# A change to a kernel

A Trainium2 kernel in Tile. Each change is traced through the code before it is run; then its result is given, and at the end why.

## The inputs

From the reference program:

~~~python
kernel_name = 'mk_decoder_preln_d1_seqx_r8_5eba38'
~~~

The reference program's inputs, by name, type and shape:

~~~text
x: float32 [2, 256, 512]
ctx_4096: float32 [2, 512, 512]
L0_attn_norm_w: float32 [512]
L0_attn_in_proj_w: float32 [18560, 512]
L0_attn_conv_w: float32 [10240, 4]
L0_attn_conv_b: float32 [10240]
L0_attn_dt_bias: float32 [128]
L0_attn_A_log: float32 [128]
L0_attn_Dp: float32 [128]
L0_attn_gnorm_w: float32 [8192]
L0_attn_out_proj_w: float32 [512, 8192]
L0_xattn_x1_scale: float32 [1]
L0_xattn_x1_zp: float32 [1]
L0_xattn_x2_scale: float32 [1]
L0_xattn_x2_zp: float32 [1]
L0_ffn_W: float32 [512, 512]
L0_ffn_b: float32 [512]
L0_ffn_A: float32 [512, 32]
L0_ffn_Bmat: float32 [32, 512]
L0_ffn_LiMEs: float32 [8, 32]
~~~

## The kernel

This version passes the check below.

~~~python
from contextlib import ExitStack
import concourse.bass as bass
import concourse.tile as tile
from concourse import bass_isa, mybir
from concourse._compat import with_exitstack
F32 = mybir.dt.float32
AF = mybir.ActivationFunctionType
ALU = mybir.AluOpType
AX = mybir.AxisListType
PSUM = bass.MemoryType.PSUM
P = 128
NB = 2
NT = 4
T = NT * P
S = T // NB
D = 512
KD = D // P
NG = 8
GJ = 8
HD = 64
DI = NG * GJ * P
NE = 8
RANK = 32
NA = T // 2
NR = T + NB * P
WARMUP = 20
ROUND = 12582912.0
GATE0, HID0, B0, C0, DT0 = 0, 64, 128, 136, 144
def power(nc, pool, var, n, name):
    r0 = pool.tile([P, n], F32, tag="rs_r0", name=f"r0_{name}")
    ex = pool.tile([P, n], F32, tag="rs_ex", name=f"ex_{name}")
    nc.gpsimd.memset(ex[:], -0.5)
    nc.gpsimd.tensor_tensor(r0[:], var, ex[:], ALU.pow)
    return r0
def newton(engine, pool, out, r0, var, n, name):
    t0 = pool.tile([P, n], F32, tag="rs_t0", name=f"t0_{name}")
    engine.tensor_tensor(t0[:], r0[:], r0[:], ALU.mult)
    engine.tensor_tensor(t0[:], t0[:], var, ALU.mult)
    engine.tensor_scalar(t0[:], t0[:], -0.5, 1.5, ALU.mult, ALU.add)
    engine.tensor_tensor(out, r0[:], t0[:], ALU.mult)
@with_exitstack
def kernel_body(
    ctx: ExitStack,
    tc: tile.TileContext,
    x: bass.AP,
    ctx_kv: bass.AP,
    norm_w: bass.AP,
    in_w: bass.AP,
    conv_w: bass.AP,
    conv_b: bass.AP,
    dt_bias: bass.AP,
    a_log: bass.AP,
    d_skip: bass.AP,
    gnorm_w: bass.AP,
    out_w: bass.AP,
    x1_scale: bass.AP,
    x1_zp: bass.AP,
    x2_scale: bass.AP,
    x2_zp: bass.AP,
    ffn_w: bass.AP,
    ffn_b: bass.AP,
    ffn_a: bass.AP,
    ffn_bm: bass.AP,
    limes: bass.AP,
    limes_t: bass.AP,
    out: bass.AP,
):
    nc = tc.nc
    manual = {mybir.EngineType.PE, mybir.EngineType.Pool, mybir.EngineType.DVE, mybir.EngineType.Activation}
    ctx.enter_context(tc.manual_schedule(engines=manual))
    const = ctx.enter_context(tc.tile_pool(name="const", bufs=1))
    wpool = ctx.enter_context(tc.tile_pool(name="weights", bufs=4))
    small = ctx.enter_context(tc.tile_pool(name="small", bufs=2))
    acc = const.tile([P, NT, D], F32, name="acc")
    nc.scalar.preload_act_table_set("natural_log_exp_and_others")
    for t in range(NT):
        nc.sync.dma_start(out=acc[:, t, :], in_=x[t * P : (t + 1) * P, :])
    ones = const.tile([P, P], F32, name="ones")
    ramp = const.tile([P, P], F32, name="ramp")
    ident = const.tile([P, P], F32, name="ident")
    nw = const.tile([P, KD], F32, name="nw")
    nc.sync.dma_start(out=nw[:], in_=norm_w)
    dtb = const.tile([P, 1], F32, name="dtb")
    alog = const.tile([P, 1], F32, name="alog")
    cw = const.tile([P, 80, 4], F32, name="cw")
    cb = const.tile([P, 80], F32, name="cb")
    ncw = const.tile([P, NG, 4], F32, name="ncw")
    gw = const.tile([P, NG * GJ], F32, name="gw")
    dsk = const.tile([P, NG * GJ], F32, name="dsk")
    sc = const.tile([P, 4], F32, name="sc")
    rsc = const.tile([P, 4], F32, name="rsc")
    hT = const.tile([P, KD, T], F32, name="hT")
    dt = const.tile([P, NT, P], F32, name="dt")
    dram = ctx.enter_context(tc.tile_pool(name="scratch", bufs=1, space=bass.MemoryType.DRAM))
    decays = dram.tile([P, NR], F32, name="decays")
    kvq = dram.tile([NB * 2, P, 2, D], F32, name="kvq")
    main = ctx.enter_context(ExitStack())
    ps_y = main.enter_context(tc.tile_pool(name="ps_y", bufs=1, space=PSUM))
    ps_misc = main.enter_context(tc.tile_pool(name="ps_misc", bufs=1, space=PSUM))
    ps_seed = main.enter_context(tc.tile_pool(name="ps_seed", bufs=1, space=PSUM))
    ps_out = main.enter_context(tc.tile_pool(name="ps_out", bufs=1, space=PSUM))
    pool = main.enter_context(tc.tile_pool(name="main", bufs=2))
    proj = ctx.enter_context(ExitStack())
    ps_proj = proj.enter_context(tc.tile_pool(name="ps_proj", bufs=2, space=PSUM))
    seed = ps_seed.tile([P, T], F32, tag="seed", name="seed")
    nc.vector.memset(ones[:], 1.0)
    nc.vector.tensor_tensor_scan(ramp[:], ones[:], ones[:], 0.0, ALU.mult, ALU.add)
    rowno = ps_misc.tile([P, P], F32, tag="misc", name="rowno")
    nc.tensor.matmul(rowno[:], ramp[0:1, :], ones[0:1, :], start=True, stop=True)
    nc.vector.tensor_tensor(ident[:], rowno[:], ramp[:], ALU.is_equal)
    warmup = ps_out.tile([P, P], F32, tag="po", name="warmup")
    for n in range(WARMUP):
        nc.tensor.matmul(warmup[:], ones[:], ones[:], start=True, stop=True)
    with ExitStack() as first:
        pro = first.enter_context(tc.tile_pool(name="pro", bufs=1))
        wdt = pool.tile([P, KD, P], F32, tag="conv", name="wdt")
        nc.sync.dma_start(out=wdt[:], in_=in_w[DT0])
        for to, of in ((dtb, dt_bias.rearrange("(h o) -> h o", o=1)), (alog, a_log.rearrange("(h o) -> h o", o=1))):
            nc.sync.dma_start(out=to[:], in_=of)
        mv = small.tile([P, NT, 2], F32, name="mv", bufs=1)
        for t in range(NT):
            st = pro.tile([P, 6], F32, tag="st", name=f"st_{t}", bufs=2)
            nc.vector.bn_stats(st[:], acc[:, t, :])
            nc.vector.bn_aggr(mv[:, t, :], st[:])
        both = pro.tile([P, NT], F32, name="both")
        nc.vector.tensor_scalar(both[:], mv[:, :, 1], 1.0 + 1e-5, 1e-10, ALU.mult, ALU.add)
        rboth = pro.tile([P, NT], F32, name="rboth")
        r0 = pro.tile([P, NT], F32, name="r0_both")
        nc.scalar.activation(r0[:], both[:], AF.Ln)
        nc.scalar.activation(r0[:], r0[:], AF.Exp, scale=-0.5)
        newton(nc.vector, small, rboth[:], r0, both[:], NT, "both")
        xh = [wpool.tile([P, 2, D], F32, tag="w", name=f"xh_{n}") for n in range(2)]
        pts = []
        for b in range(NB):
            for t in range(2):
                tt = 2 * b + t
                nc.vector.tensor_scalar(
                    xh[b][:, t, :], acc[:, tt, :], mv[:, tt, 0:1], rboth[:, tt : tt + 1], ALU.subtract, ALU.mult
                )
            if b == 0:
                halves = [
                    ps.tile([P, 2, S], F32, tag=tag, name=f"pt_0_{tag}")[:]
                    for ps, tag in ((ps_misc, "misc"), (ps_y, "py"))
                ]
            else:
                halves = [
                    ps_proj.tile([P, 2, S], F32, tag=tag, name=f"pt_1_{tag}")[:] for tag in "xy"
                ]
            pts.append(halves)
            for k in range(KD):
                for t in range(2):
                    nc.tensor.transpose(
                        halves[k // 2][:, k % 2, t * P : (t + 1) * P], xh[b][:, t, k * P : (k + 1) * P], ident[:]
                    )
        pdt = ps_out.tile([P, T], F32, tag="po", name="pdt")
        for b in range(NB):
            batch = slice(b * S, (b + 1) * S)
            nc.vector.tensor_tensor(
                hT[:, 0:2, batch], pts[b][0], nw[:, 0:2].unsqueeze(2).to_broadcast([P, 2, S]), ALU.mult
            )
            for k in range(2, KD):
                nc.scalar.mul(hT[:, k, batch], pts[b][1][:, k - 2, :], nw[:, k : k + 1])
            for k in range(KD):
                nc.tensor.matmul(pdt[:, batch], wdt[:, k, :], hT[:, k, batch], start=(k == 0), stop=(k == KD - 1))
        nega = pro.tile([P, 1], F32, name="nega")
        nc.scalar.activation(nega[:], alog[:], AF.Exp)
        nc.vector.tensor_scalar(nega[:], nega[:], -1.0, None, ALU.mult)
        soft0, soft1, soft2 = (
            wpool.tile([P, 4 * T], F32, tag="wo", name=f"soft_{n}", bufs=3) for n in range(3)
        )
        e, v, u, lg = (soft0[:, n * T : (n + 1) * T] for n in range(4))
        within, dth, across = soft1[:, 0:T], soft1[:, T : 2 * T], soft2[:, 0 : NB * P]
        nc.scalar.activation(e, pdt[:], AF.Abs, bias=dtb[:])
        nc.scalar.activation(e, e, AF.Exp, scale=-1.0)
        nc.vector.tensor_scalar(v, pdt[:], dtb[:], 0.0, ALU.add, ALU.max)
        nc.vector.tensor_scalar(u, e, 1.0, None, ALU.add)
        nc.scalar.activation(lg, u, AF.Ln)
        nc.vector.scalar_tensor_tensor(u, u, 1.0, e, ALU.subtract, ALU.subtract)
        nc.vector.tensor_tensor(v, v, u, ALU.subtract)
        nc.vector.tensor_tensor(dth, v, lg, ALU.add)
        nc.scalar.activation(within, dth, AF.Exp, scale=nega[:])
        zeros = pro.tile([P, P], F32, name="zeros")
        nc.gpsimd.memset(zeros[:], 0.0)
        for b in range(NB):
            nc.vector.tensor_tensor_scan(
                across[:, b * P : (b + 1) * P],
                within[:, (2 * b + 1) * P : (2 * b + 2) * P],
                zeros[:],
                1.0,
                ALU.mult,
                ALU.add,
            )
        nc.vector.memset(within.rearrange("h (t i) -> h t i", i=P)[:, :, 0:1], 0.0)
        nc.sync.dma_start(out=decays[:, T:NR], in_=across)
        nc.sync.dma_start(out=decays[:, 0:T], in_=within)
    def dt_by_tokens():
        ptd = ps_y.tile([P, NT, P], F32, tag="py", name="ptd")
        for t in range(NT):
            nc.tensor.transpose(ptd[:, t, :], dth[:, t * P : (t + 1) * P], ident[:])
        nc.vector.tensor_copy(dt[:], ptd[:])
    res = {}
    def residual(n):
        if n == 0:
            res["var"] = small.tile([P, NT], F32, name="vare", bufs=1)
            nc.vector.tensor_scalar(res["var"][:], mv[:, :, 1], 1e-5, None, ALU.add)
            res["r0"] = power(nc, small, res["var"][:], NT, "l0")
        elif n == 1:
            res["rstd"] = small.tile([P, NT], F32, name="rstd_l0", bufs=1)
            newton(nc.gpsimd, small, res["rstd"][:], res["r0"], res["var"][:], NT, "l0")
        else:
            t = n - 2
            x1 = pool.tile([P, D], F32, tag="conv", name=f"x1_{t}")
            nc.vector.tensor_scalar(
                x1[:], acc[:, t, :], mv[:, t, 0:1], res["rstd"][:, t : t + 1], ALU.subtract, ALU.mult
            )
            nc.gpsimd.tensor_tensor(acc[:, t, :], acc[:, t, :], x1[:], ALU.add)
    def quantise(n):
        b, m = divmod(n, 2)
        w = wpool.tile([P, 2, D], F32, tag="w", name=f"kvin_{n}")
        nc.sync.dma_start(
            out=w[:], in_=ctx_kv[b, 2 * m * P : (2 * m + 2) * P].rearrange("(k p) n -> p k n", p=P)
        )
        yield
        nc.scalar.activation(w[:], w[:], AF.Relu, bias=sc[:, 3:4], scale=rsc[:, 2:3])
        yield
        nc.vector.tensor_scalar(w[:], w[:], 255.0, ROUND, ALU.min, ALU.add)
        nc.vector.tensor_scalar(w[:], w[:], ROUND, sc[:, 3:4], ALU.subtract, ALU.subtract)
        nc.sync.dma_start(out=kvq[n], in_=w[:])
        yield
    loads = []
    lo, hi = slice(0, KD // 2), slice(KD // 2, KD)
    h00, h10, h11 = hT[:, lo, 0:S], hT[:, hi, 0:S], hT[:, hi, S:T]
    h01 = hT[:, lo, S:T]
    hs = const.tile([P, 4, KD // 2, S], F32, name="hs")
    t1, t2, t3, t4 = (hs[:, n] for n in range(4))
    def sum_inputs():
        nc.gpsimd.tensor_tensor(t1, h00, h01, ALU.subtract)
        nc.gpsimd.tensor_tensor(t2, h11, t1, ALU.add)
        nc.gpsimd.tensor_tensor(t3, h11, h01, ALU.subtract)
        nc.gpsimd.tensor_tensor(t4, t2, h10, ALU.subtract)
    def project(pp, w):
        for k in range(KD):
            nc.tensor.matmul(pp, w[:, k, :], hT[:, k, :], start=(k == 0), stop=(k == KD - 1))
    def multiply(out, w, h, clear=False):
        for k in range(KD // 2):
            nc.tensor.matmul(out, w[:, k, :], h[:, k, :], start=clear and k == 0, stop=(k == KD // 2 - 1), skip_group_check=True)
    def by_batch(ap):
        return ap.rearrange("p (b s) -> p b s", b=NB)
    class Conv:
        def __init__(self, dst, pvs, w, c, name):
            self.dst, self.w = dst, w
            self.a = pool.tile([P, T], F32, tag="conv", name=f"conv_{name}")
            av, n = by_batch(self.a[:]), NB // len(pvs)
            self.parts = [(av[:, i * n : (i + 1) * n], pv) for i, pv in enumerate(pvs)]
            for a, pv in self.parts:
                nc.scalar.activation(a, pv, AF.Identity, bias=cb[:, c : c + 1], scale=w[:, 3:4])
        def finish(self):
            for d in range(1, 4):
                for a, pv in self.parts:
                    nc.vector.scalar_tensor_tensor(
                        a[:, :, d:], pv[:, :, : S - d], self.w[:, 3 - d : 4 - d], a[:, :, d:], ALU.mult, ALU.add
                    )
            nc.scalar.activation(self.dst, self.a[:], AF.Silu)
    class Tile:
        def __init__(self, c):
            self.c, self.name, self.plain = c, f"{c}", c <= GJ
            self.rows = HID0 + c, GATE0 + c
            self.lT, self.mT = [], []
    class State:
        def __init__(self, g):
            self.g, self.name, self.plain = g, f"bc_{g}", g <= 1
            self.rows = B0 + g, C0 + g
    def load(z):
        z.w = wpool.tile([P, 2, KD, P], F32, tag="w", name=f"w_{z.name}")
        for n, r in enumerate(z.rows):
            nc.sync.dma_start(out=z.w[:, n], in_=in_w[r])
        if isinstance(z, Tile):
            z.dec = load_decays(z.c)
    def sum_weights(z):
        if not z.plain:
            a11, a12, a21, a22 = (z.w[:, r, h, :] for r in range(2) for h in (lo, hi))
            s = pool.tile([P, 3, KD // 2, P], F32, tag="ws", name=f"ws_{z.name}")
            s1, s2, s4 = (s[:, n] for n in range(3))
            s3 = a21
            nc.gpsimd.tensor_tensor(s1, a21, a22, ALU.add)
            nc.gpsimd.tensor_tensor(s2, s1, a11, ALU.add)
            nc.gpsimd.tensor_tensor(s3, a21, a11, ALU.add)
            nc.gpsimd.tensor_tensor(s4, s2, a12, ALU.add)
            z.a11, z.a12, z.a22, z.s1, z.s2, z.s3, z.s4 = a11, a12, a22, s1, s2, s3, s4
    def begin(z):
        if isinstance(z, State) and z.plain:
            c = ps_out.tile([P, T], F32, tag="po", name=f"c_{z.g}")
            if z.g == 0:
                b = ps_misc.tile([P, T], F32, tag="misc", name="b_0")
            else:
                b = ps_proj.tile([P, T], F32, tag="x", name=f"b_{z.g}")
            z.xy = b[:], c[:]
        else:
            z.xy = [ps_proj.tile([P, T], F32, tag=n, name=f"{n}_{z.name}")[:] for n in "xy"]
        if z.plain:
            for n in range(2):
                project(z.xy[n], z.w[:, n])
            return
        z.h0, z.h1, z.g0, z.all = (z.xy[n][:, half] for n in range(2) for half in (slice(0, S), slice(S, T)))
        multiply(z.g0, z.s3, t3, clear=True)
        multiply(z.all, z.s2, t2)
        multiply(z.h0, z.a11, h00, clear=True)
        multiply(z.h1, z.s1, t1)
    def copy_first(z):
        if not z.plain:
            z.first = pool.tile([P, 2, S], F32, tag="first", name=f"first_{z.name}", bufs=1)
            nc.scalar.copy(z.first[:, 1], z.g0)
            nc.scalar.copy(z.first[:, 0], z.h0)
    def sum_begun(z):
        if not z.plain:
            z.g1 = pool.tile([P, S], F32, tag="g1", name=f"g1_{z.name}")[:]
            u = pool.tile([P, S], F32, tag="u", name=f"u_{z.name}", bufs=1)
            nc.vector.tensor_tensor(u[:], z.all, z.first[:, 0], ALU.subtract)
            nc.vector.tensor_tensor(z.h1, z.h1, u[:], ALU.subtract)
            nc.vector.tensor_tensor(z.g1, z.h1, z.first[:, 1], ALU.add)
            nc.vector.tensor_tensor(z.g0, z.g0, u[:], ALU.subtract)
    def complete(z):
        if not z.plain:
            multiply(z.h0, z.a12, h10)
            multiply(z.h1, z.s4, h11)
            multiply(z.g0, z.a22, t4)
    def start_conv(z):
        if isinstance(z, Tile):
            z.hid = pool.tile([P, T], F32, tag="hid", name=f"hid_{z.c}", bufs=3)
            z.convs = [Conv(z.hid[:], [by_batch(z.xy[0])], cw[:, z.c], z.c, f"h_{z.c}")]
            return
        g = z.g
        z.sT = [pool.tile([P, T], F32, tag=f"{n}T", name=f"{n}T_{g}", bufs=1) for n in "bc"]
        z.convs = [Conv(z.sT[0][:], [by_batch(z.xy[0])], cw[:, 64 + g], 64 + g, f"b_{g}")]
        if z.plain:
            pvs, w = [by_batch(z.xy[1])], cw[:, 72 + g]
        else:
            pvs, w = [a.unsqueeze(1) for a in (z.g0, z.g1)], ncw[:, g]
        z.convs.append(Conv(z.sT[1][:], pvs, w, 72 + g, f"c_{g}"))
    def gates(z, half):
        if half == 0:
            z.gate = pool.tile([P, T], F32, tag="gate", name=f"gate_{z.c}", bufs=3)
        cols = slice(half * S, (half + 1) * S)
        if not z.plain:
            nc.scalar.activation(z.gate[:, cols], (z.g0, z.g1)[half], AF.Silu, scale=-1.0)
        elif half == 0:
            nc.scalar.activation(z.gate[:], z.xy[1], AF.Silu)
    def inside(g, bT, cT):
        pcb = ps_misc.tile([P, NT, P], F32, tag="misc", name=f"pcb_{g}")
        for t in range(NT):
            tok = slice(t * P, (t + 1) * P)
            nc.tensor.matmul(pcb[:, t, :], bT[:, tok], cT[:, tok], start=True, stop=True)
        inner = pool.tile([P, NT + NB, P], F32, tag="inner", name=f"inner_{g}")
        nc.scalar.copy(inner[:, 0:NT, :], pcb[:])
        return inner
    def between(g, bT, cT, inner, bank):
        ps, tag = bank
        pcr = ps.tile([P, NB, P], F32, tag=tag, name=f"pcr_{g}")
        for b in range(NB):
            tok0 = slice(b * S, b * S + P)
            tok1 = slice(b * S + P, (b + 1) * S)
            nc.tensor.matmul(pcr[:, b, :], bT[:, tok0], cT[:, tok1], start=True, stop=True)
        nc.scalar.copy(inner[:, NT : NT + NB, :], pcr[:])
    def load_decays(c):
        decs = []
        for n in range(2):
            dec = pool.tile([P, NR], F32, tag="dec", name=f"dec_{c}_{n}", bufs=5)
            loads.append(
                nc.sync.dma_start(out=dec[:], in_=decays[2 * c + n].partition_broadcast(P))
            )
            decs.append(dec)
        return decs
    def by_tokens(z, bank):
        c = z.c
        ps, tag = ((ps_misc, "misc"), (ps_y, "py"))[bank]
        pht = ps.tile([P, NT, 2, HD], F32, tag=tag, name=f"pht_{c}")
        for t in range(NT):
            nc.tensor.transpose(
                pht[:, t].rearrange("p h d -> p (h d)"), z.hid[:, t * P : (t + 1) * P], ident[:]
            )
        z.hc = pool.tile([P, NT, 2, HD], F32, tag="hc", name=f"hc_{c}", bufs=2)
        for t in range(NT):
            for n in range(2):
                h = 2 * c + n
                nc.scalar.mul(z.hc[:, t, n], pht[:, t, n], dt[:, t, h : h + 1])
    def decayed(z, n):
        dec = z.dec[n]
        lT = pool.tile([P, NT + NB, P], F32, tag="lT", name=f"lT_{z.c}_{n}", bufs=3)
        nc.vector.tensor_tensor_scan(
            lT[:, 0:NT, :].rearrange("p t i -> p (t i)"), dec[:, 0:T], seed[:], 0.0, ALU.mult, ALU.add
        )
        nc.vector.tensor_tensor_scan(
            lT[:, 0:NT, :].rearrange("p t i -> p (t i)"), dec[:, 0:T], seed[:], 0.0, ALU.mult, ALU.add
        )
        for b in range(NB):
            nc.scalar.mul(lT[:, NT + b, :], dec[:, T + b * P : T + (b + 1) * P], lT[:, 2 * b, P - 1 : P])
        z.lT.append(lT)
    def weighted(z, n, inner):
        m = pool.tile([P, NT + NB, P], F32, tag="mT", name=f"mT_{z.c}_{n}", bufs=6)
        nc.gpsimd.tensor_tensor(m[:], z.lT[n][:], inner[:], ALU.mult)
        z.mT.append(m)
    def heads(z):
        ps, tag = ((ps_y, "py"), (ps_misc, "misc"))[z.c % 2]
        z.py = ps.tile([P, T], F32, tag=tag, name=f"py_{z.c}")
        for b in range(NB):
            t, x = 2 * b, NT + b
            for s, part in enumerate((slice(t, x + 1, x - t), slice(t + 1, t + 2))):
                for n in range(2):
                    nc.tensor.matmul(
                        z.py[n * HD : (n + 1) * HD, b * S + s * P : (b + 1) * S],
                        z.hc[:, 2 * b + s, n, :],
                        z.mT[n][:, part, :],
                        start=(s == 0),
                        stop=(s == 1),
                    )
    def gated(z, sqsum, yw):
        c, hid, gate, py = z.c, z.hid, z.gate, z.py
        y = pool.tile([P, T], F32, tag="y", name=f"y_{c}", bufs=1)
        nc.vector.scalar_tensor_tensor(
            py[:], hid[:], dsk[:, c : c + 1], py[:], ALU.mult, ALU.add
        )
        nc.vector.tensor_tensor(y[:], py[:], gate[:], ALU.mult)
        if c % GJ == 0:
            nc.scalar.activation(sqsum[:], y[:], AF.Square)
        else:
            sq = pool.tile([P, T], F32, tag="sq", name=f"sq_{c}", bufs=1)
            nc.scalar.activation(sq[:], y[:], AF.Square)
            nc.gpsimd.tensor_tensor(sqsum[:], sqsum[:], sq[:], ALU.add)
        nc.scalar.mul(yw, y[:], gw[:, c : c + 1])
    def norm(o):
        g = o.g
        pss = ps_y.tile([P, NT, P], F32, tag="py", name=f"pss_{g}")
        for t in range(NT):
            nc.tensor.transpose(pss[:, t, :], o.sqsum[:, t * P : (t + 1) * P], ident[:])
        var = small.tile([P, NT], F32, tag="var", name=f"var_{g}")
        nc.vector.tensor_reduce(var[:], pss[:], AX.X, ALU.add)
        nc.vector.tensor_scalar(var[:], var[:], 1.0 / (GJ * P), 1e-5, ALU.mult, ALU.add)
        o.rstd = small.tile([P, NT], F32, tag="rstd", name=f"rstd_{g}")
        newton(nc.gpsimd, small, o.rstd[:], power(nc, small, var[:], NT, f"g{g}"), var[:], NT, f"g{g}")
    class Out:
        def __init__(self, g):
            self.g, self.plain = g, g == NG - 1
            self.yw, self.wo, self.s1, self.t1, self.banks = [], [], [], [], []
    def new_yw(o):
        o.yw.append(pool.tile([P, 2, T], F32, tag="yw", name=f"yw_{o.g}_{len(o.yw)}", bufs=8))
    def left(o, r, h):
        return [w[:, h, r * S : (r + 1) * S] for w in o.yw]
    def right(o, h, n):
        cols = slice(n * (D // 2), (n + 1) * (D // 2))
        return [w[:, i, h, cols] for w in o.wo for i in range(2)]
    def load_wo(o):
        for m in range(2):
            w = wpool.tile([P, 2, 2, D], F32, tag="wo", name=f"wo_{o.g}_{m}", bufs=3)
            r0 = (o.g * GJ + 4 * m) * P
            nc.sync.dma_start(
                out=w[:], in_=out_w[r0 : r0 + 4 * P].rearrange("(i h p) o -> p i h o", p=P, h=2)
            )
            o.wo.append(w)
    def sum_s1s3(o, k):
        w = o.yw[k]
        s1 = pool.tile([P, S], F32, tag="s1", name=f"s1_{o.g}_{k}", bufs=5)
        nc.gpsimd.tensor_tensor(s1[:], w[:, 0, S:T], w[:, 1, S:T], ALU.add)
        nc.gpsimd.tensor_tensor(w[:, 0, S:T], w[:, 0, 0:S], w[:, 0, S:T], ALU.subtract)
        o.s1.append(s1[:])
    def sum_s2(o, k):
        w = o.yw[k]
        nc.gpsimd.tensor_tensor(w[:, 0, 0:S], o.s1[k], w[:, 0, 0:S], ALU.subtract)
    def sum_s4(o, k):
        w = o.yw[k]
        nc.gpsimd.tensor_tensor(w[:, 1, 0:S], w[:, 1, 0:S], w[:, 0, 0:S], ALU.subtract)
    def sum_t1(o, m):
        w = o.wo[m]
        t1 = pool.tile([P, 2, S], F32, tag="t1", name=f"t1_{o.g}_{m}")
        nc.gpsimd.tensor_tensor(t1[:], w[:, :, 0, S:D], w[:, :, 0, 0:S], ALU.subtract)
        o.t1.append(t1)
    def sum_t2(o, m):
        w = o.wo[m]
        nc.gpsimd.tensor_tensor(w[:, :, 0, 0:S], w[:, :, 1, S:D], o.t1[m][:], ALU.subtract)
    def sum_t3(o, m):
        w = o.wo[m]
        nc.gpsimd.tensor_tensor(w[:, :, 0, S:D], w[:, :, 1, S:D], w[:, :, 0, S:D], ALU.subtract)
    def sum_t4(o, m):
        w = o.wo[m]
        nc.gpsimd.tensor_tensor(w[:, :, 1, 0:S], w[:, :, 0, 0:S], w[:, :, 1, 0:S], ALU.subtract)
    usual_sums = {
        -4: [(sum_s1s3, 0)],
        -2: [(sum_s1s3, 1)],
        0: [(sum_s1s3, 2)],
        2: [(sum_s1s3, 3), (sum_t1, 0), (sum_t1, 1)],
        3: [(sum_s2, 0), (sum_s2, 1), (sum_s2, 2), (sum_s2, 3), (sum_t2, 0), (sum_t2, 1)],
        4: [(sum_t3, 0), (sum_t3, 1)],
        5: [(sum_s4, 0), (sum_s4, 1), (sum_s4, 2), (sum_s4, 3)],
        6: [(sum_t4, 0), (sum_t4, 1)],
    }
    last_sums = {n + (n >= 4): of for n, of in usual_sums.items()}
    turns_of_sums = [usual_sums] * (NG - 2) + [last_sums]
    def block(o, lhs, rhs, name, split):
        o.po = ps_out.tile([P, 2, S], F32, tag="po", name=f"{name}_{o.g}")
        for t in range(2):
            if t == split:
                yield
            for k in range(GJ // 2):
                nc.tensor.matmul(
                    o.po[:, t, :], lhs[k][:, t * P : (t + 1) * P], rhs[k], start=(k == 0), stop=(k == GJ // 2 - 1)
                )
    def add_block(o, r, n):
        cols = slice(n * (D // 2), (n + 1) * (D // 2))
        for t in range(2):
            tt = 2 * r + t
            nc.vector.scalar_tensor_tensor(
                acc[:, tt, cols], o.po[:, t, :], o.rstd[:, tt : tt + 1], acc[:, tt, cols], ALU.mult, ALU.add
            )
    def seventh(o, m, split):
        sub, add = ALU.subtract, ALU.add
        early = o.g == NG - 2
        split = 1 if split else None
        if m == 0:
            yield from block(o, left(o, 0, 0), right(o, 0, 0), "m1", split)
            o.u = pool.tile([P, 2, S], F32, tag="ou", name=f"ou_{o.g}", bufs=1)
            nc.scalar.copy(o.u[:], o.po[:])
        elif m == 1:
            yield from block(o, left(o, 0, 1), right(o, 1, 0), "m2", split)
            nc.vector.tensor_tensor(o.po[:], o.po[:], o.u[:], add)
            ends_of.append(lambda: add_block(o, 0, 0))
        elif m == 2:
            yield from block(o, left(o, 0, 0), right(o, 0, 0), "m6", split)
            nc.vector.tensor_tensor(o.u[:], o.po[:], o.u[:], add)
            if early:
                nc.vector.tensor_tensor(o.u4[:], o.u4[:], o.u[:], add)
        elif m == 3:
            yield from block(o, o.s1, [t[:, i] for t in o.t1 for i in range(2)], "m5", split)
            o.u4 = pool.tile([P, 2, S], F32, tag="ou4", name=f"ou4_{o.g}", bufs=1)
            if early:
                nc.scalar.copy(o.u4[:], o.po[:])
            else:
                nc.vector.tensor_tensor(o.u4[:], o.po[:], o.u[:], add)
        elif m == 4:
            yield from block(o, left(o, 1, 0), right(o, 0, 1), "m7", split)
            nc.vector.tensor_tensor(o.u[:], o.po[:], o.u[:], add)
            nc.vector.tensor_tensor(o.po[:], o.po[:], o.u4[:], add)
            add_block(o, 1, 1)
        elif m == 5:
            yield from block(o, left(o, 0, 1), right(o, 1, 1), "m3", split)
            nc.vector.tensor_tensor(o.po[:], o.po[:], o.u4[:], add)
            add_block(o, 0, 1)
        else:
            yield from block(o, left(o, 1, 1), right(o, 1, 0), "m4", split)
            nc.vector.tensor_tensor(o.po[:], o.u[:], o.po[:], sub)
            add_block(o, 1, 0)
    def project_out(o, t, tiles):
        for j in tiles:
            nc.tensor.matmul(
                o.banks[t],
                o.yw[j // 2][:, j % 2, t * P : (t + 1) * P],
                o.wo[j // 4][:, j // 2 % 2, j % 2, :],
                start=(j == 0),
                stop=(j == GJ - 1),
            )
    def add_out(o, t):
        nc.vector.scalar_tensor_tensor(
            acc[:, t, :], o.banks[t], o.rstd[:, t : t + 1], acc[:, t, :], ALU.mult, ALU.add
        )
    last = main.enter_context(tc.tile_pool(name="last", bufs=1))
    fa = last.tile([P, KD, RANK], F32, name="fa")
    lim = last.tile([NE, RANK], F32, name="lim")
    limT = last.tile([RANK, NE], F32, name="limT")
    fb8 = last.tile([P, NE], F32, name="fb8")
    s12 = last.tile([P, 1], F32, name="s12")
    mzp = last.tile([P, 1], F32, name="mzp")
    mhalf = last.tile([P, 1], F32, name="mhalf")
    warm = last.tile([P, 1], F32, name="warm")
    kv, ends = [], {}
    def load_small():
        for n, to in enumerate((gw,)):
            nc.sync.dma_start(out=to[:], in_=gnorm_w)
        for half in range(2):
            nc.sync.dma_start(
                out=dsk[half * HD : (half + 1) * HD, :], in_=d_skip[half].partition_broadcast(HD)
            )
        for n, a in enumerate((x1_scale, x1_zp, x2_scale, x2_zp)):
            nc.sync.dma_start(out=sc[:, n : n + 1], in_=a.partition_broadcast(P))
        nc.sync.dma_start(out=fa[:], in_=ffn_a.rearrange("(k p) r -> p k r", p=P))
        nc.sync.dma_start(out=lim[:], in_=limes)
        nc.sync.dma_start(out=limT[:], in_=limes_t)
        nc.sync.dma_start(out=fb8[:], in_=ffn_b[0:NE].partition_broadcast(P))
    def scales():
        nc.vector.tensor_scalar(ncw[:], cw[:, 72:80], -1.0, None, ALU.mult)
        nc.vector.reciprocal(rsc[:, 0:1], sc[:, 0:1])
        nc.vector.reciprocal(rsc[:, 2:3], sc[:, 2:3])
        nc.vector.tensor_tensor(s12[:], sc[:, 0:1], sc[:, 2:3], ALU.mult)
        nc.gpsimd.memset(mhalf[:], -0.5)
    def load_last():
        fbm = pool.tile([P, D], F32, tag="cT", name="fbm", bufs=1)
        ends["fbm"] = fbm
        nc.sync.dma_start(out=fbm[0:RANK, :], in_=ffn_bm)
        nc.sync.dma_start(out=fbm[RANK : RANK + 1, :], in_=ffn_b.rearrange("(o d) -> o d", o=1))
        for n in range(2 * NB):
            w = wpool.tile([P, 2, D], F32, tag="w", name=f"kv_{n}")
            nc.sync.dma_start(out=w[:], in_=kvq[n])
            kv.append(w)
        ends["wf"] = wpool.tile([P, KD, D], F32, tag="wo", name="wf", bufs=3)
        nc.sync.dma_start(out=ends["wf"][:], in_=ffn_w.rearrange("(k p) o -> p k o", p=P))
    class Rows:
        def __init__(self, t):
            self.t, self.acc = t, acc[:, t, :]
        def stats(self, name):
            t = self.t
            st = small.tile([P, 6], F32, tag="t_st", name=f"st_{name}_{t}")
            nc.vector.bn_stats(st[:], self.acc)
            self.mv = small.tile([P, 2], F32, tag="t_mv", name=f"mv_{name}_{t}", bufs=4)
            nc.vector.bn_aggr(self.mv[:], st[:])
            self.var = small.tile([P, 1], F32, tag="t_var", name=f"var_{name}_{t}", bufs=4)
            nc.vector.tensor_scalar(self.var[:], self.mv[:, 1:2], 1e-5, None, ALU.add)
            self.r0 = small.tile([P, 1], F32, tag="t_r0", name=f"r0_{name}_{t}", bufs=4)
            nc.gpsimd.tensor_tensor(self.r0[:], self.var[:], mhalf[:], ALU.pow)
        def scaled(self, name, scale):
            t = self.t
            t0 = small.tile([P, 1], F32, tag="t_t0", name=f"t0_{name}_{t}")
            nc.vector.scalar_tensor_tensor(t0[:], self.r0[:], self.r0[:], self.var[:], ALU.mult, ALU.mult)
            nc.vector.tensor_scalar(t0[:], t0[:], -0.5, 1.5, ALU.mult, ALU.add)
            r = small.tile([P, 1], F32, tag="t_r", name=f"r_{name}_{t}")
            if scale is None:
                nc.vector.tensor_tensor(r[:], self.r0[:], t0[:], ALU.mult)
            else:
                nc.vector.scalar_tensor_tensor(r[:], self.r0[:], t0[:], scale, ALU.mult, ALU.mult)
            self.x = pool.tile([P, D], F32, tag="hid", name=f"x_{name}_{t}", bufs=3)
            nc.vector.tensor_scalar(self.x[:], self.acc, self.mv[:, 0:1], r[:], ALU.subtract, ALU.mult)
        def quantise(self):
            x = self.x
            nc.scalar.activation(x[:], x[:], AF.Relu, bias=sc[:, 1:2])
            nc.vector.tensor_scalar(x[:], x[:], 255.0, ROUND, ALU.min, ALU.add)
            nc.vector.tensor_scalar(x[:], x[:], ROUND, sc[:, 1:2], ALU.subtract, ALU.subtract)
        def transpose(self, name, tag, bufs):
            ps, bank = ((ps_misc, "misc"), (ps_y, "py"))[self.t % 2]
            self.pt = ps.tile([P, KD, P], F32, tag=bank, name=f"pt_{name}_{self.t}")
            for k in range(KD):
                nc.tensor.transpose(self.pt[:, k, :], self.x[:, k * P : (k + 1) * P], ident[:])
            self.xT = pool.tile([P, KD, P], F32, tag=tag, name=f"xT_{name}_{self.t}", bufs=bufs)
            nc.scalar.copy(self.xT[:], self.pt[:])
        def product(self, bank, of, stop=True, ks=range(KD)):
            for k in ks:
                nc.tensor.matmul(bank, self.xT[:, k, :], of(k), start=(k == 0), stop=(stop and k == KD - 1))
    rows = [Rows(t) for t in range(NT)]
    def bank(name):
        return ends["ps"].tile([P, T], F32, tag="bank", name=name)[:]
    def context(t):
        rows[t].pq = bank(f"pq_{t}")
        rows[t].product(rows[t].pq, lambda k: kv[2 * (t // 2) + k // 2][:, k % 2, :])
    def add_context(t):
        nc.vector.scalar_tensor_tensor(acc[:, t, :], rows[t].pq, s12[:], acc[:, t, :], ALU.mult, ALU.add)
    sel = last.tile([P, 2, NB, NE], F32, name="sel")
    def odd(ap):
        return ap.rearrange("p (a two) -> p a two", two=2)[:, :, 1]
    def begin_select():
        ends["pa"] = ps_seed.tile([P, 2, NB, NE], F32, tag="seed", name="pa")
        ends["zT"] = pool.tile([P, T], F32, tag="sqsum", name="zT", bufs=1)
        ends["zp"] = pool.tile([P, T], F32, tag="bT", name="zp", bufs=1)
        nc.gpsimd.memset(ends["zp"][RANK : RANK + 1, :], 1.0)
    def select(t):
        xT, pa, zT, wf = rows[t].xT, ends["pa"], ends["zT"], ends["wf"]
        pz = ps_out.tile([RANK, P], F32, tag="po", name=f"pz_{t}")
        tok = slice(t * P, (t + 1) * P)
        for k in range(KD):
            nc.tensor.matmul(pz[:], fa[:, k, :], xT[:, k, :], start=(k == 0), stop=(k == KD - 1))
        nc.scalar.copy(zT[0:RANK, tok], pz[:])
        b, half = divmod(t, 2)
        part = slice(half * HD, (half + 1) * HD)
        for k in range(KD):
            nc.tensor.matmul(
                pa[part, 0, b, :], odd(xT[:, k, :]), wf[:, k, 0:NE], start=(k == 0), stop=(k == KD - 1)
            )
    def select_delta(t):
        b, half = divmod(t, 2)
        part = slice(half * HD, (half + 1) * HD)
        tok = slice(t * P, (t + 1) * P)
        nc.tensor.matmul(
            ends["pa"][part, 1, b, :], odd(ends["zT"][0:RANK, tok]), limT[:], start=True, stop=True
        )
    def feed_forward(t, ks=range(KD)):
        if ks[0] == 0:
            rows[t].pf = bank(f"pf_{t}")
        rows[t].product(rows[t].pf, lambda k: ends["wf"][:, k, :], stop=False, ks=ks)
    def weights_of_experts():
        pa = ends["pa"]
        nc.vector.tensor_tensor(
            sel[:, 0], pa[:, 0], fb8[:].unsqueeze(1).to_broadcast([P, NB, NE]), ALU.add
        )
        nc.vector.tensor_copy(sel[:, 1], pa[:, 1])
        mx = last.tile([P, 2], F32, name="mx")
        nc.vector.tensor_reduce(mx[:], sel[:], AX.XY, ALU.max, apply_absolute_value=True)
        mall = last.tile([P, 2], F32, name="mall")
        nc.gpsimd.partition_all_reduce(mall[:], mx[:], P, bass_isa.ReduceOp.max)
        nc.vector.tensor_scalar(mall[:], mall[:], 1e-6, None, ALU.max)
        nc.vector.reciprocal(mall[:], mall[:])
        lo = last.tile([P, NB, NE], F32, name="lo")
        nc.vector.tensor_scalar(lo[:], sel[:, 0], mall[:, 0:1], None, ALU.mult)
        nc.vector.scalar_tensor_tensor(lo[:], sel[:, 1], mall[:, 1:2], lo[:], ALU.mult, ALU.add)
        def each(ap):
            return ap.unsqueeze(2).to_broadcast([P, NB, NE])
        red = last.tile([P, NB], F32, name="red")
        nc.vector.tensor_reduce(red[:], lo[:], AX.X, ALU.max)
        nc.vector.tensor_tensor(lo[:], lo[:], each(red[:]), ALU.subtract)
        nc.scalar.activation(lo[:], lo[:], AF.Exp, scale=0.5)
        nc.vector.tensor_reduce(red[:], lo[:], AX.X, ALU.add)
        nc.vector.reciprocal(red[:], red[:])
        nc.vector.tensor_tensor(lo[:], lo[:], each(red[:]), ALU.mult)
        top = last.tile([P, NB, NE], F32, name="top")
        for b in range(NB):
            nc.vector.max(top[:, b, :], lo[:, b, :])
        mk = last.tile([P, NB, NE], F32, name="mk")
        nc.vector.tensor_tensor(mk[:], lo[:], each(top[:, :, 1]), ALU.subtract)
        nc.scalar.activation(mk[:], mk[:], AF.Exp, scale=-2.0)
        nc.vector.tensor_scalar(mk[:], mk[:], 1.0, None, ALU.add)
        nc.vector.reciprocal(mk[:], mk[:])
        nc.vector.tensor_tensor(lo[:], lo[:], mk[:], ALU.mult)
        nc.vector.tensor_reduce(red[:], lo[:], AX.X, ALU.add)
        nc.vector.tensor_scalar(red[:], red[:], 1e-9, None, ALU.add)
        nc.vector.reciprocal(red[:], red[:])
        nc.vector.tensor_tensor(lo[:], lo[:], each(red[:]), ALU.mult)
        return lo
    def experts(lo):
        zT, zp, fbm = (ends[n] for n in ("zT", "zp", "fbm"))
        pwT = ps_misc.tile([NE, NA], F32, tag="misc", name="pwT")
        for b in range(NB):
            nc.tensor.matmul(pwT[:, b * P : (b + 1) * P], lo[:, b, :], ident[:], start=True, stop=True)
        feed_forward(3, range(1, 2))
        wT = last.tile([NE, NA], F32, name="wT")
        nc.vector.tensor_copy(wT[:], pwT[:])
        pmx = ps_y.tile([RANK, NA], F32, tag="py", name="pmx")
        nc.tensor.matmul(pmx[:], lim[:], wT[:], start=True, stop=True)
        feed_forward(3, range(2, KD))
        nc.vector.scalar_tensor_tensor(
            zp[0:RANK, :].rearrange("r (a two) -> r a two", two=2),
            zT[0:RANK, :].rearrange("r (a two) -> r a two", two=2),
            0.5,
            pmx[:].unsqueeze(2).to_broadcast([RANK, NA, 2]),
            ALU.mult,
            ALU.mult,
        )
        for t in range(NT):
            pf = rows[t].pf
            nc.tensor.matmul(pf, zp[0 : RANK + 1, t * P : (t + 1) * P], fbm[0 : RANK + 1, :], start=False, stop=True)
        for t in range(NT):
            pf = rows[t].pf
            out_t = pool.tile([P, D], F32, tag="lT", name=f"out_{t}", bufs=3)
            nc.vector.tensor_tensor(out_t[:], acc[:, t, :], pf, ALU.add)
            nc.sync.dma_start(out=out[t * P : (t + 1) * P, :], in_=out_t[:])
    outs = [Out(g) for g in range(NG)]
    ends_of = []
    def finish(pair):
        for z in pair:
            heads(z)
        for z in pair:
            g, j = divmod(z.c, GJ)
            o = outs[g]
            if j == 0:
                o.sqsum = pool.tile([P, T], F32, tag="sqsum", name=f"sqsum_{g}", bufs=1)
            if j % 2 == 0:
                new_yw(o)
            gated(z, o.sqsum, o.yw[-1][:, j % 2, :])
    GT = GJ + 1
    BC = GJ // 2
    order = []
    for g in range(NG):
        for q in range(GT):
            if q != BC:
                order.append((g, q, Tile(g * GJ + q - (q > BC))))
            elif g + 1 < NG:
                order.append((g, q, State(g + 1)))
    order += [(NG, q, None) for q in range(2)]
    usual = {1: (0, 0), 2: (1, 1), 4: (2, 0), 5: (3, 0), 6: (4, 0), 7: (5, 0), 8: (6, 1)}
    turns = [usual] * (NG - 2) + [{1: (0, 0), 2: (1, 0), 3: (3, 0), 5: (2, 0), 6: (4, 0), 7: (5, 0), 8: (6, 0)}]
    going = []
    inner = {}
    last_o = outs[NG - 1]
    def products_of_state(g, q):
        if g < NG and q == GT - 2:
            inner[g] = inside(g, *state.sT)
        if g < NG and q == GT - 1:
            between(g, *state.sT, inner[g], (ps_misc, "misc"))
    pair = []
    sum_inputs()
    load(order[0][2])
    state = State(0)
    load(state)
    nc.sync.dma_start(out=cw[:], in_=conv_w)
    nc.sync.dma_start(out=cb[:], in_=conv_b)
    load_small()
    for s, (g, q, z) in enumerate(order):
        z1, z2 = (order[s - n][2] if s >= n else None for n in (1, 2))
        tile1 = isinstance(z1, Tile)
        c = g * GJ + q - (q > BC) if q != BC or g == NG else None
        if z:
            begin(z)
        if order[min(s + 1, len(order) - 1)][2]:
            load(order[s + 1][2])
            sum_weights(order[s + 1][2])
        while ends_of:
            ends_of.pop()()
        n, part = divmod(s - GJ, GT)
        if 0 <= n < 2 * NB and part <= 2:
            if part == 0:
                part_of_context = quantise(n)
            next(part_of_context)
        if z1:
            start_conv(z1)
        if tile1:
            gates(z1, 0)
        if z:
            copy_first(z)
        if g > 0:
            products_of_state(g + 1, q)
        if tile1 and s > 1:
            decayed(z1, 0)
            weighted(z1, 0, inner[z1.c // GJ])
        if s == 1:
            state.convs[1].finish()
        if z1:
            if tile1:
                gates(z1, 1)
            z1.convs[0].finish()
        if q == 2 and 0 < g < NG:
            norm(outs[g - 1])
        if z:
            sum_begun(z)
        if z1 and not tile1:
            z1.convs[1].finish()
            state = z1
        for o, turn in ((outs[g] if g < NG else None, q - GT), (outs[g - 1], q)):
            if o and 0 <= o.g <= g and not o.plain:
                for stage, n in turns_of_sums[o.g].get(turn, ()):
                    stage(o, n)
        if tile1 and s > 1:
            decayed(z1, 1)
            weighted(z1, 1, inner[z1.c // GJ])
        if s == 1:
            inner[0] = inside(0, *state.sT)
            between(0, *state.sT, inner[0], (ps_y, "py"))
            nc.vector.tensor_copy(
                seed[:].rearrange("p (t i) -> p t i", t=NT), ident[:].unsqueeze(1).to_broadcast([P, NT, P])
            )
            for n in range(2):
                decayed(z1, n)
            for n in range(2):
                weighted(z1, n, inner[0])
        if g == 0:
            products_of_state(1, q)
        if g == NG and q == 0 or 0 < g < NG and q == 1:
            with tc.issue_after(loads[7].ins):
                load_wo(outs[g - 1])
        for n in (1, 2):
            turn = q + (n - 1) * GT
            if 0 <= g - n < NG - 1 and turn in turns[g - n]:
                going.append(seventh(outs[g - n], *turns[g - n][turn]))
        if going and next(going[0], True):
            going.pop()
        if g == NG and q == 0:
            proj.close()
            ends["ps"] = main.enter_context(tc.tile_pool(name="ps_tail", bufs=4, space=PSUM))
            last_o.banks.append(ps_out.tile([P, T], F32, tag="po", name="po_0")[:])
            project_out(last_o, 0, range(6))
        elif g == NG:
            last_o.banks += [bank(f"po_{t}") for t in range(1, NT)]
            project_out(last_o, 1, range(6))
            project_out(last_o, 2, range(2))
        if s == 0:
            begin(state)
            start_conv(state)
            state.convs[0].finish()
            dt_by_tokens()
        if isinstance(z2, Tile):
            pair.append(z2)
        done = len(pair) == 2 or len(pair) == 1 and q < 2 and g > 0
        if done:
            finish(pair)
            pair = []
        if z:
            complete(z)
        if tile1:
            by_tokens(z1, int(done))
        if 2 <= s < 2 + 2 + NT:
            residual(s - 2)
        if s == 1:
            scales()
        if isinstance(z, Tile) and z.c == NG * GJ - 1:
            load_last()
    project_out(last_o, 0, range(6, 7))
    project_out(last_o, 2, range(2, 6))
    norm(last_o)
    project_out(last_o, 0, range(7, GJ))
    add_out(last_o, 0)
    rows[0].stats("l1")
    project_out(last_o, 1, range(6, GJ))
    add_out(last_o, 1)
    rows[1].stats("l1")
    for t in range(2):
        rows[t].scaled("l1", rsc[:, 0:1])
    for t in range(2):
        rows[t].quantise()
    project_out(last_o, 2, range(6, GJ))
    add_out(last_o, 2)
    rows[2].stats("l1")
    project_out(last_o, 3, range(GJ))
    add_out(last_o, 3)
    rows[3].stats("l1")
    for t in range(2):
        rows[t].transpose("l1", "hc", 2)
    for t in range(2, NT):
        rows[t].scaled("l1", rsc[:, 0:1])
    for t in range(2, NT):
        rows[t].quantise()
    context(0)
    add_context(0)
    rows[0].stats("l2")
    context(1)
    add_context(1)
    rows[1].stats("l2")
    begin_select()
    for t in range(2):
        rows[t].scaled("l2", None)
    for t in range(2, NT):
        rows[t].transpose("l1", "hc", 2)
    context(2)
    add_context(2)
    rows[2].stats("l2")
    rows[2].scaled("l2", None)
    for t in range(2):
        rows[t].transpose("l2", "dec", 5)
    context(3)
    nc.scalar.activation(warm[:], rows[1].mv[:, 1:2], AF.Exp, scale=-1.0)
    add_context(3)
    rows[3].stats("l2")
    rows[3].scaled("l2", None)
    for t in range(2):
        select(t)
    feed_forward(0)
    for t in range(2):
        select_delta(t)
    for t in range(2, NT):
        rows[t].transpose("l2", "dec", 5)
    feed_forward(1, range(2))
    for t in range(2, NT):
        select(t)
    for t in range(2, NT):
        select_delta(t)
    lo = weights_of_experts()
    feed_forward(1, range(2, KD))
    feed_forward(2)
    feed_forward(3, range(1))
    experts(lo)
def kernel(**inputs):
    import numpy as np
    import concourse.bacc as bacc
    from concourse.bass_utils import run_bass_kernel_spmd
    a = {k: np.asarray(v) for k, v in inputs.items()}
    by_channel = {
        "norm_w": a["L0_attn_norm_w"].reshape(-1, P).T,
        "conv_w": a["L0_attn_conv_w"].reshape(-1, P, 4).transpose(1, 0, 2),
        "conv_b": a["L0_attn_conv_b"].reshape(-1, P).T,
        "gnorm_w": a["L0_attn_gnorm_w"].reshape(-1, P).T,
    }
    operands = [
        ("x", a["x"].reshape(T, D)),
        ("ctx_kv", a["ctx_4096"]),
        ("norm_w", by_channel["norm_w"]),
        ("in_w", a["L0_attn_in_proj_w"].reshape(-1, P, KD, P).transpose(0, 3, 2, 1)),
        ("conv_w", by_channel["conv_w"]),
        ("conv_b", by_channel["conv_b"]),
        ("dt_bias", a["L0_attn_dt_bias"]),
        ("a_log", a["L0_attn_A_log"]),
        ("d_skip", a["L0_attn_Dp"].reshape(-1, 2).T),
        ("gnorm_w", by_channel["gnorm_w"]),
        ("out_w", a["L0_attn_out_proj_w"].T),
        ("x1_scale", a["L0_xattn_x1_scale"]),
        ("x1_zp", a["L0_xattn_x1_zp"]),
        ("x2_scale", a["L0_xattn_x2_scale"]),
        ("x2_zp", a["L0_xattn_x2_zp"]),
        ("ffn_w", a["L0_ffn_W"].T),
        ("ffn_b", a["L0_ffn_b"]),
        ("ffn_a", a["L0_ffn_A"]),
        ("ffn_bm", a["L0_ffn_Bmat"]),
        ("limes", a["L0_ffn_LiMEs"]),
        ("limes_t", a["L0_ffn_LiMEs"].T),
    ]
    nc = bacc.Bacc("TRN2", target_bir_lowering=False, num_devices=1)
    arrays, args = {}, []
    for name, v in operands:
        v = np.ascontiguousarray(v)
        arrays[f"in_{name}"] = v
        args.append(
            nc.dram_tensor(f"in_{name}", v.shape, mybir.dt.from_np(v.dtype), kind="ExternalInput").ap()
        )
    args.append(nc.dram_tensor("out_0", (T, D), F32, kind="ExternalOutput").ap())
    with tile.TileContext(nc) as tc:
        kernel_body(tc, *args)
    r = run_bass_kernel_spmd(nc, [arrays], core_ids=[0])
    return r.results[0]["out_0"].reshape(NB, S, D)
~~~

## The check

Each version is built for the chip and then run in the instruction-level simulator with its race detector on. The run must end, and the outputs must be finite and agree with the reference within bounds. A version can fail by a data race, a semaphore race, a deadlock, NaN or inf, wrong values, a read of memory that it has not written, or a refusal by the build. The simulator fills memory that was never written with NaN and refuses most reads of bytes that still belong to an earlier tile. Tile gives a tile its slot at its first write; tiles of one tag take their slots in the order in which the code first writes them, while other ready work may be reordered; a deadlock over slots is found when the kernel is built.

## Change 1, to the kernel above

~~~diff
--- before.py
+++ after.py
@@ -378,6 +378,9 @@
             nc.tensor.transpose(
                 pht[:, t].rearrange("p h d -> p (h d)"), z.hid[:, t * P : (t + 1) * P], ident[:]
             )
+        z.pht = pht
+    def times_dt(z):
+        c, pht = z.c, z.pht
         z.hc = pool.tile([P, NT, 2, HD], F32, tag="hc", name=f"hc_{c}", bufs=2)
         for t in range(NT):
             for n in range(2):
@@ -386,9 +389,6 @@
     def decayed(z, n):
         dec = z.dec[n]
         lT = pool.tile([P, NT + NB, P], F32, tag="lT", name=f"lT_{z.c}_{n}", bufs=3)
-        nc.vector.tensor_tensor_scan(
-            lT[:, 0:NT, :].rearrange("p t i -> p (t i)"), dec[:, 0:T], seed[:], 0.0, ALU.mult, ALU.add
-        )
         nc.vector.tensor_tensor_scan(
             lT[:, 0:NT, :].rearrange("p t i -> p (t i)"), dec[:, 0:T], seed[:], 0.0, ALU.mult, ALU.add
         )
@@ -813,6 +813,8 @@
         if tile1 and s > 1:
             decayed(z1, 0)
             weighted(z1, 0, inner[z1.c // GJ])
+        if isinstance(z2, Tile):
+            times_dt(z2)
         if s == 1:
             state.convs[1].finish()
         if z1:
~~~

### Trace

1. The hunks, in order.
 - `by_tokens`: ends after the four PE transposes into `pht` (tag "misc" in `ps_misc` or "py" in `ps_y`, each bufs=1) and stores `z.pht`. The eight ACT `nc.scalar.mul` into `hc` (tag "hc", bufs=2) become `times_dt(z)`.
 - `decayed`: one of two identical DVE scans into `lT[:, 0:NT]` is removed.
 - Main loop: `times_dt(z2)` is called after `decayed(z1, 0)`/`weighted(z1, 0, ...)`, one trip after the transposes.

2. Removed scan. Is any value lost? Both scans read `dec[:, 0:T]` and `seed[:]`, start from 0.0, and overwrite the same slice; neither reads `lT`. The remaining scan writes all 512 columns before `nc.scalar.mul(lT[:, NT + b, :], ...)` reads `lT[:, 2 * b, P - 1 : P]`. Closed.

3. Names. Is `z.pht` set before `times_dt`? The tile that is z1 at trip s is z2 at s+1. At s=1, `by_tokens(z1, ...)` runs for order[0]; at s=2, `times_dt(z2)` uses it. `c` and `pht` are both bound, and `dt` is written by `dt_by_tokens()` at s=0. The mul is ACT reading PSUM and writing SBUF, which the Trainium skill's PSUM page allows. Closed.

4. `hc` slots. `finish(pair)` comes later in the trip than `times_dt(z2)`, so `heads` finds `z.hc`. A pair holds at most two tiles, and "hc" has 2 slots; the next `times_dt` follows the previous pair's `heads`. Closed.

5. `pht` slots. It now lives from the end of trip s to the middle of trip s+1. Which other "misc" or "py" tile is first written between? `heads` in `finish` precedes `by_tokens` in trip s, and its trip s+1 call follows `times_dt`. `norm` (py, q=2) also follows `times_dt`. What precedes it is:
 `if g > 0: products_of_state(g + 1, q)`
 which calls `inside` at q=7 and `between(..., (ps_misc, "misc"))` at q=8; both write "misc". For g=0 the call stands after `decayed(z1, 1)`, hence after `times_dt`.

6. Bank choice by hand: `by_tokens(z1, int(done))`, 0 is misc, 1 is py. For g=0..6, s = 9g+q.
 - First trips: s=1, `pair` is empty, done False, `pht_0` in misc; s=2 times it before any other misc write. s=2 gives misc again; s=3 completes a pair and gives py.
 - Group 0, s=6 and s=7: misc; the state products at s=7 and s=8 come after `times_dt`. No conflict.
 - Group 1, s=14 (q=5): z2=order[12], the pair completes and is emptied; z1=order[13] is State(2), so there is no `by_tokens`.
 - s=15 (q=6): z2=order[13] is State(2), so `pair` stays empty and done is False. z1=order[14] is Tile c=12, so `pht_12` takes the only "misc" slot.
 - s=16 (q=7, g=1): `products_of_state(2, 7)` calls `inside(2, ...)`, whose `pcb_2` needs "misc". `times_dt` for c=12 is still below.

7. Can the slot be freed early? `pht_12` is released only after all its accessors, including the eight muls of `times_dt`. `manual` lists PE and Activation, so their order is the written one. On ACT, `nc.scalar.copy(inner[:, 0:NT, :], pcb[:])` stands before those muls. So the PE matmul into `pcb_2` waits for `pht_12`'s release; the ACT copy waits for that matmul; the muls sit behind the copy. The cycle is closed, on every schedule.

8. Could the old contents be overwritten instead? Slot assignment waits for release, so no race or stale read occurs; the wait never ends.

9. Remaining places. At s=17 (q=8), `pht_13` from s=16 is again in misc (done False, one tile in the pair), and `pcr_2` needs misc before its muls: a second instance. For g=7, `products_of_state(8, q)` does nothing. Last trips: s=71 and s=72 call `times_dt` for the last tiles, with no state products. Those close.

10. Weighing: the scan removal and the new names are sound. The certain fault is the slot cycle on "misc", first at s=16 between `pht_12` and `pcb_2`. The forecast is a deadlock found when the kernel is built.

Verdict before the run: it deadlocks (chance of passing: 3 in 100).

### Result

The version deadlocked.

~~~text
DeadlockException: Deadlock detected!
Tile wo_1_1_1919 (needed by I-1920, InstDMACopy from kernel.py::455) is waiting for a slot of tag 'wo' of pool 'weights' (bufs=3); all of that tag's slots are held by wo_0_0_1001, wo_0_1_1003, wo_1_0_1917.
Tile dec_15_1_1554 (needed by I-1555, InstDMACopy from kernel.py::369) is waiting for a slot of tag 'dec' of pool 'main' (bufs=5); all of that tag's slots are held by dec_13_0_1358, dec_13_1_1360, dec_14_0_1473, dec_14_1_1475, dec_15_0_1552.
Tile w_17_1761 (needed by I-1762, InstDMACopy from kernel.py::276) is waiting for a slot of tag 'w' of pool 'weights' (bufs=4); all of that tag's slots are held by kvin_1_1656, w_14_1470, w_15_1549, w_16_1644.
Tile pcb_2_1569 (needed by I-1570, InstMatmult from kernel.py::352) is waiting for a slot of tag 'misc' of pool 'ps_misc' (bufs=1); all of that tag's slots are held by pht_12_1534.
If the tiles on a line above must be live at the same time, raise bufs= for their tag or give some of them another tag.
  line 996, in kernel: with tile.TileContext(nc) as tc:
~~~

## Trying a fix

Steps 5 to 7 found this fault: line 352 is the matmul in `inside`, whose `pcb_2_1569` needs the one "misc" slot that `pht_12_1534` holds. The "wo", "dec" and "w" lines are loads stalled behind it. `times_dt(z2)` must precede `products_of_state(g + 1, q)`; step 9's `pht_13` needs the same.

~~~diff
--- before.py
+++ after.py
@@ -809,4 +809,6 @@
         if z:
             copy_first(z)
+        if isinstance(z2, Tile):
+            times_dt(z2)
         if g > 0:
             products_of_state(g + 1, q)
@@ -814,6 +816,4 @@
             decayed(z1, 0)
             weighted(z1, 0, inner[z1.c // GJ])
-        if isinstance(z2, Tile):
-            times_dt(z2)
         if s == 1:
             state.convs[1].finish()
~~~

The eight muls now stand on ACT before the copies out of `pcb` and `pcr`, so each `pht` is released before "misc" is needed again. Nothing between `by_tokens` and the new place writes "misc" or "py". Two "hc" slots still suffice, because the heads of a finished pair precede the next `times_dt`. No tile or byte is added. The remaining risk is another slot wait hidden by this one, which the recount did not find. Chance of passing: 95 in 100.

The patched version passed the check.

The run confirms that the build finds no slot cycle and that the check passes with one scan in `decayed`; the patched version was not run on a chip. The patch cures the fault for the check and keeps both parts of the change. It gives up only the place of the muls behind `decayed(z1, 0)`. "`times_dt(z2)` must precede" does not fix which call is moved: by the code, the state products could instead be moved after `times_dt(z2)`, as they stand in group 0; no run tried that. That the load lines are "stalled behind it" is likely, but no run isolated it.

## Why change 1 failed

A slot of a bufs=1 tag is freed only after every reader of its tile, so no reader may stand, on an engine kept in written order, behind an instruction that needs the next tile of that tag. With more slots the same holds of the later tile that must take the reader's slot. The rule comes from `bufs=1`, the `manual` engines and the build's refusal. In the passing kernel the muls stood in `by_tokens`, directly after the transposes, before the next write of the tag.

On a chip. The build stops while the instructions are being ordered, so no program exists and nothing reaches a chip.

The trace in hindsight. Steps 6 and 7 decided it, and both hold: the bank choice by hand gives the two tiles, and the Activation order closes the cycle. The result also bears out step 8, since the build waits for the slot rather than overwriting.

Step 9's second instance was not reported by the failing build. The patched version removes it too, since its `times_dt(z2)` also precedes `between`. It keeps the scan removal, so its pass bears out step 2 for the check.

To carry over. When a change moves the last reader of a tile in a bufs=1 tag to a later place, list every first write of that tag between the old and new place. Then check whether that write, or an instruction depending on it, stands on a manually ordered engine before the reader or before an instruction that the reader waits for.
